# A change to a kernel

A Trainium2 kernel in Tile for eight cores. Each change is traced through the code before it is run; then its result is given, and at the end why.

## The inputs

From the reference program:

~~~python
kernel_name = 'mk_perceiver_d1_seqx_r2_0fbcc1'
~~~

The reference program's inputs, by name, type and shape, before any split over the cores:

~~~text
x: bfloat16 [1, 256, 512]
ctx_1024: bfloat16 [1, 25088, 512]
L0_xattn_Wk: bfloat16 [512, 512]
L0_xattn_Wv: bfloat16 [512, 512]
L0_xattn_bv: bfloat16 [512]
L0_xattn_Wq: bfloat16 [512, 512]
L0_xattn_bq: bfloat16 [512]
L0_xattn_Wo: bfloat16 [512, 512]
L0_xattn_bo: bfloat16 [512]
L0_attn_W1: bfloat16 [512, 512]
L0_attn_W2: bfloat16 [512, 512]
L0_attn_bias: bfloat16 [512]
L0_attn_embeddings_table: bfloat16 [21, 512]
L0_ffn_router_w: bfloat16 [8, 512]
L0_ffn_expert_bias: bfloat16 [8]
L0_ffn_w1: bfloat16 [8, 1024, 512]
L0_ffn_w3: bfloat16 [8, 1024, 512]
L0_ffn_w2: bfloat16 [8, 512, 1024]
L0_ffn_sw1: bfloat16 [2, 1024, 512]
L0_ffn_sw3: bfloat16 [2, 1024, 512]
L0_ffn_sw2: bfloat16 [2, 512, 1024]
~~~

## The kernel

This version passes the check below.

~~~python
import numpy as np
from concourse import mybir
import concourse.bass as bass
from concourse.masks import make_identity
BF = mybir.dt.bfloat16
F = mybir.dt.float32
U = mybir.dt.uint32
I32 = mybir.dt.int32
AF = mybir.ActivationFunctionType
ALU = mybir.AluOpType
AX = mybir.AxisListType
ENG = mybir.EngineType
G8 = [list(range(8))]
EIGHT = ("core_a", "core_b", "hbm")
EPS = 1e-5
KEYS = 3136
SCALE = 512.0 ** -0.5
OP, STAGE = 0, 1
TS = [0, 1, 2, 3, 4, 5, 6, 7, 12, 8, 9, 10, 11]
W = 36
def input_shard_spec():
    return {
        "ctx_1024": (None, EIGHT, None),
        "L0_xattn_Wo": (EIGHT, None),
        "L0_xattn_bo": (EIGHT,),
        "L0_ffn_w1": (None, EIGHT, None),
        "L0_ffn_w3": (None, EIGHT, None),
        "L0_ffn_w2": (None, None, EIGHT),
        "L0_ffn_sw1": (None, EIGHT, None),
        "L0_ffn_sw3": (None, EIGHT, None),
        "L0_ffn_sw2": (None, None, EIGHT),
    }
def _tables():
    t = np.zeros((8, 128, W + 256), np.float32)
    for r in range(8):
        t[r, :, 0:W] = (16 * r - 20 + np.arange(W) >= 0)[None, :]
        for f in range(64):
            d = 64 * r + f
            h, j, two = d // 256, (d % 256) // 2, d % 2
            t[r, j, W + (2 * h + two) * 64 + f] = 1.0
    return t
def kernel(tc, ins, outs):
    nc = tc.nc
    x = ins["x"]
    ctx = ins["ctx_1024"]
    out = outs[0]
    tab = nc.inline_tensor(_tables(), name="rank_tables")
    V, A, T, P_ = nc.vector, nc.scalar, nc.tensor, nc.gpsimd
    SY = mybir.DependencyInfo(mybir.DependencyClass.Sync, mybir.DependencyReason.DATA)
    def after(dma, on):
        tc.add_manual_dep(dma.ins, on.ins.name, SY, reason="keep the DMA queues short for an exchange")
    with (
        tc.sbuf_pool(name="c", bufs=1) as cp,
        tc.psum_pool(name="s", bufs=5) as ps,
        tc.psum_pool(name="o", bufs=2) as po,
        tc.psum_pool(name="m", bufs=1) as pm,
        tc.manual_schedule(),
    ):
        def sb(shape, dt, name, bufs=1):
            return cp.tile(shape, dt, name=name, bufs=bufs)
        def st():
            return ps.tile([128, 512], F, name="s")
        def mt():
            return pm.tile([128, 512], F, name="m")
        def bcopy(dst, src):
            V.tensor_scalar(dst.bitcast(U), src.bitcast(U), 0, None, op0=ALU.bitwise_or)
        def acopy(dst, src):
            A.copy(dst.bitcast(BF), src.bitcast(BF))
        wqs = ins["L0_xattn_Wq"][:, :].rearrange("(c p) d -> p c d", p=128)
        wq = [sb([128, 4, 256], BF, f"wq{h}") for h in range(2)]
        A.dma_start(out=wq[0][:], in_=wqs[:, :, 0:256])
        brow = sb([3, 512], BF, "brow")
        for i, nm_ in enumerate(("L0_xattn_bq", "L0_xattn_bv", "L0_attn_bias")):
            if i == 2:
                A.dma_start(out=wq[1][:], in_=wqs[:, :, 256:512])
            A.dma_start(out=brow[i : i + 1, :], in_=ins[nm_][:].unsqueeze(0))
        busy = sb([128, 512], BF, "busy")
        V.memset(busy[:], 1.0)
        warmup = po.tile([128, 512], F, name="o")
        def keep_clock(n):
            for _ in range(n):
                T.matmul(warmup[:], lhsT=busy[:, 0:128], rhs=busy[:], start=True, stop=True)
        keep_clock(6)
        idb = sb([128, 128], BF, "idb")
        make_identity(nc, idb[:])
        idf = sb([128, 128], F, "idf")
        make_identity(nc, idf[:])
        mean_w = sb([128, 128], BF, "mean_w")
        V.memset(mean_w[:], 1.0 / 512.0)
        ones = sb([128, 128], F, "ones")
        V.memset(ones[:], 1.0)
        onesb = sb([128, 128], BF, "onesb")
        V.memset(onesb[:], 1.0)
        mhalf = sb([32, 1], F, "mhalf")
        V.memset(mhalf[:], -0.5)
        ebz = sb([128, 8], BF, "ebz")
        V.memset(ebz[:], 0.0)
        ct = sb([128, 1024], BF, "ctxt")
        V.memset(ct[:], 0.0)
        vo_own = sb([128, 5, 64], BF, "vo_own")
        V.memset(vo_own[:, 4, :], 0.0)
        pr = sb([128, 2, 3328], BF, "pr")
        V.memset(pr[:, :, KEYS:], 0.0)
        warm = sb([1, 8], F, "warm")
        V.memset(warm[:], 1.0)
        A.activation(warm[:, 0:1], warm[:, 1:2], AF.Exp)
        iot = sb([128, 8], F, "iot")
        for e in range(8):
            P_.memset(iot[:, e : e + 1], float(e))
        pid = nc.sync.partition_id()
        xo = sb([32, 512], BF, "xo")
        nc.sync.dma_start(out=xo[:], in_=x[0, bass.ds(pid * 32, 32), :])
        wk = sb([128, 4, 512], BF, "wk")
        nc.sync.dma_start(out=wk[:], in_=ins["L0_xattn_Wk"][:, :].rearrange("(c p) d -> p c d", p=128))
        nc.sync.dma_start(out=ct[0:32, :], in_=ctx[0, 3072:3136, :].rearrange("(p two) d -> p (two d)", two=2))
        et = sb([21, 512], BF, "et")
        nc.sync.dma_start(out=et[:], in_=ins["L0_attn_embeddings_table"][:, :])
        rw = sb([8, 512], BF, "rw")
        nc.sync.dma_start(out=rw[:], in_=ins["L0_ffn_router_w"][:, :])
        cs = []
        def load_ctx(t):
            c = sb([128, 1024], BF, f"ctx{t}")
            cs.append(c)
            return nc.sync.dma_start(
                out=c[:], in_=ctx[0, 256 * t : 256 * t + 256, :].rearrange("(p two) d -> p (two d)", two=2)
            )
        for t in range(4):
            load_ctx(t)
        stt = sb([32, 6], F, "stt")
        mv = sb([32, 2], F, "mv")
        V.bn_stats(stt[:], xo[:])
        V.bn_aggr(mv[:], stt[:])
        rs0 = sb([32, 1], F, "rs0")
        ve0 = sb([32, 1], F, "ve0")
        V.tensor_scalar(ve0[:], mv[:, 1:2], EPS, None, op0=ALU.add)
        P_.tensor_tensor(rs0[:], ve0[:], mhalf[:], op=ALU.pow)
        xn = sb([32, 512], BF, "xn")
        wqT = sb([128, 2, 512], F, "wqT")
        def wq_transpose(h):
            pt = st()
            for c in range(4):
                T.transpose(pt[:, c * 128 : c * 128 + 128], wq[h][:, c, :].bitcast(F), idf[:])
            bcopy(wqT[:, h, :], pt[:])
        wq_transpose(0)
        V.tensor_scalar(xn[:], xo[:], mv[:, 0:1], rs0[:, 0:1], op0=ALU.subtract, op1=ALU.mult)
        wq_transpose(1)
        wqTb = wqT[:].bitcast(BF).rearrange("p h (e two) -> p h e two", two=2)
        pt = st()
        ptb = pt[:].bitcast(BF)
        for ci in range(4):
            h, two = ci // 2, ci % 2
            T.transpose(ptb[:, ci * 32 : ci * 32 + 32], xn[:, 256 * h + two : 256 * h + 256 : 2], idb[0:32, 0:32])
        xnT = sb([128, 4, 32], BF, "xnT")
        A.copy(xnT[:], ptb[:, 0:128].rearrange("p (c t) -> p c t", c=4))
        pt = st()
        ptb = pt[:].bitcast(BF)
        for c in range(4):
            T.transpose(ptb[:, c * 4 : c * 4 + 3], brow[:, c * 128 : c * 128 + 128], idb[0:3, 0:3])
        for ci in range(4):
            h, two = ci // 2, ci % 2
            T.transpose(ptb[:, 16 + ci * 4 : 19 + ci * 4], brow[:, 256 * h + two : 256 * h + 256 : 2], idb[0:3, 0:3])
        bcol = sb([128, 8, 3], F, "bcol")
        A.copy(bcol[:], ptb[:, 0:32].rearrange("p (c k) -> p c k", k=4)[:, :, 0:3])
        keep_clock(1)
        pq = mt()
        for m in range(4):
            for ci in range(4):
                h, two = ci // 2, ci % 2
                T.matmul(
                    pq[:, m * 32 : m * 32 + 32],
                    lhsT=wqTb[:, h, m * 128 : m * 128 + 128, two],
                    rhs=xnT[:, ci, :],
                    start=(ci == 0),
                    stop=(ci == 3),
                )
        qpT = sb([128, 4, 32], BF, "qpT")
        V.tensor_tensor(
            qpT[:],
            pq[:, 0:128].rearrange("p (m t) -> p m t", m=4),
            bcol[:, 0:4, 0:1].to_broadcast([128, 4, 32]),
            op=ALU.add,
        )
        bvb = sb([128, 4], BF, "bvb")
        V.tensor_copy(bvb[:], bcol[:, 0:4, 1])
        ctT = sb([128, 128], F, "ctT")
        pt = st()
        for h in range(2):
            for two in range(2):
                o = (2 * h + two) * 32
                T.transpose(
                    pt[:, o : o + 32], ct[0:32, two * 512 + 256 * h : two * 512 + 256 * h + 256].bitcast(F), idf[0:32, 0:32]
                )
        acopy(ctT[:], pt[:, 0:128])
        keep_clock(1)
        pq2 = mt()
        for ci in range(4):
            h, two = ci // 2, ci % 2
            for m in range(4):
                T.matmul(
                    pq2[:, ci * 32 : ci * 32 + 32],
                    lhsT=wk[:, m, 256 * h + two : 256 * h + 256 : 2],
                    rhs=qpT[:, m, :],
                    start=(m == 0),
                    stop=(m == 3),
                )
        qk_own = sb([128, 32, 4], BF, "qk_own")
        qk_ready = V.tensor_scalar(
            qk_own[:].rearrange("p t c -> p c t"), pq2[:, 0:128].rearrange("p (c t) -> p c t", c=4), SCALE, None, op0=ALU.mult
        )
        qk = sb([128, 8, 32, 4], BF, "qk")
        with tc.collective(replica_groups=G8, shared_outs=[qk[:]], sems=1) as cc:
            (r,) = cc.sems
            inc = cc.remote_dma_broadcast_einops(
                qk[:].rearrange("p r t c -> p r (t c)"), qk_own[:].rearrange("p t c -> p (t c)"), remote_sem=r,
                repeat="R p f -> S p R f",
            )
            cc.wait_inc(r, inc, acquire=[qk[:]])
        qkv = qk[:].rearrange("p r t c -> p (r t) c")
        for t in range(4, 12):
            d = load_ctx(t)
            if t == 4:
                after(d, qk_ready)
        xw = []
        for g in range(2):
            w = sb([W, 512], BF, f"xw{g}")
            if g == 0:
                nc.sync.dma_start(out=w[0:4, :], in_=x[0, bass.ds(((pid * 4 + 59) % 64) * 4, 4), :])
                nc.sync.dma_start(out=w[4:20, :], in_=x[0, bass.ds(((pid + 15) % 16) * 16, 16), :])
                nc.sync.dma_start(out=w[20:36, :], in_=x[0, bass.ds(pid * 16, 16), :])
            else:
                nc.sync.dma_start(out=w[:], in_=x[0, bass.ds(pid * 16 + 108, W), :])
            xw.append(w)
        rt = sb([128, W + 256], F, "rt")
        nc.sync.dma_start(out=rt[:], in_=tab[bass.ds(pid, 1), :, :].rearrange("o p f -> p (o f)"))
        wv = sb([128, 4, 512], BF, "wv")
        nc.sync.dma_start(out=wv[:], in_=ins["L0_xattn_Wv"][:, :].rearrange("(c p) d -> p c d", p=128))
        wo = sb([64, 512], BF, "wo")
        nc.sync.dma_start(out=wo[:], in_=ins["L0_xattn_Wo"][:, :])
        bo = sb([1, 64], BF, "bo")
        nc.sync.dma_start(out=bo[:], in_=ins["L0_xattn_bo"][:].unsqueeze(0))
        nc.sync.dma_start(out=ebz[0:1, :], in_=ins["L0_ffn_expert_bias"][:].unsqueeze(0))
        UO = [4, 0, 1, 2, 3]
        w13n, w2n = {}, {}
        def load_moe(u):
            w = sb([128, 2, 2, 512], BF, f"w13_{u}")
            first = None
            for k, (nm_, snm) in enumerate((("L0_ffn_w1", "L0_ffn_sw1"), ("L0_ffn_w3", "L0_ffn_sw3"))):
                src = ins[snm][0:2, :, :] if u == 4 else ins[nm_][2 * u : 2 * u + 2, :, :]
                d = nc.sync.dma_start(out=w[:, k], in_=src.rearrange("e p d -> p e d"))
                first = first or d
            w13n[u] = w
            w = sb([128, 4, 2, 128], BF, f"w2_{u}")
            src = ins["L0_ffn_sw2"][0:2, :, :] if u == 4 else ins["L0_ffn_w2"][2 * u : 2 * u + 2, :, :]
            for e in range(2):
                nc.sync.dma_start(out=w[:, :, e, :], in_=src[e].rearrange("(p i) k -> p i k", i=4))
            w2n[u] = w
            return first
        load_moe(4)
        load_moe(0)
        wa = []
        for nm_ in ("L0_attn_W1", "L0_attn_W2"):
            w = sb([128, 4, 512], BF, nm_)
            for h in range(2):
                nc.sync.dma_start(
                    out=w[:, 2 * h : 2 * h + 2, :],
                    in_=ins[nm_][256 * h : 256 * h + 256, :].rearrange("(j two) o -> j two o", two=2),
                )
            wa.append(w)
        load_moe(1)
        pt = st()
        ptb = pt[:].bitcast(BF)
        for ci in range(4):
            h, two = ci // 2, ci % 2
            T.transpose(ptb[:, ci * 32 : ci * 32 + 21], et[:, 256 * h + two : 256 * h + 256 : 2], idb[0:21, 0:21])
            T.transpose(ptb[:, 128 + ci * 8 : 136 + ci * 8], rw[:, 256 * h + two : 256 * h + 256 : 2], idb[0:8, 0:8])
        etT = sb([128, 4, 21], BF, "etT")
        A.copy(etT[:], ptb[:, 0:128].rearrange("p (c k) -> p c k", c=4)[:, :, 0:21])
        rwT = sb([128, 4, 8], BF, "rwT")
        A.copy(rwT[:], ptb[:, 128:160].rearrange("p (c k) -> p c k", c=4))
        etR = sb([128, 4, 20], BF, "etR")
        for k in range(20):
            P_.tensor_copy(etR[:, :, k : k + 1], etT[:, :, 20 - k : 21 - k])
        cT = {}
        def ctx_transpose(t):
            if t % 2 == 0:
                cT[t // 2] = sb([128, 2, 512], F, "k4", 8)
            dst = cT[t // 2][:, t % 2, :]
            pt = st()
            for h in range(2):
                for two in range(2):
                    o = (2 * h + two) * 128
                    T.transpose(
                        pt[:, o : o + 128], cs[t][:, two * 512 + 256 * h : two * 512 + 256 * h + 256].bitcast(F), idf[:]
                    )
            if t % 2 == 0:
                bcopy(dst, pt[:])
            else:
                acopy(dst, pt[:])
        nm = sb([128, 2, 8], F, "nm")
        cm = sb([128, 2, 8], F, "cm")
        ls = sb([128, 2, 8], F, "ls")
        def softmax_part(b, i, s_ap, k0, n):
            if i == 0:
                V.tensor_reduce(nm[:, b, 0:1], s_ap, axis=AX.X, op=ALU.max, negate=True)
            else:
                V.tensor_reduce(cm[:, b, i : i + 1], s_ap, axis=AX.X, op=ALU.max, negate=True)
                V.tensor_tensor(nm[:, b, i : i + 1], nm[:, b, i - 1 : i], cm[:, b, i : i + 1], op=ALU.min)
            A.activation(
                pr[:, b, k0 : k0 + n], s_ap, AF.Exp, bias=nm[:, b, i : i + 1], accum_out=ls[:, b, i : i + 1]
            )
        def scores(b, i):
            s = st()
            for t in range(2):
                v = cT[i][:, t, :].bitcast(BF).rearrange("j (h two p d) -> j h p two d", h=2, two=2, d=2)
                for ci in range(4):
                    T.matmul(
                        s[:, t * 256 : t * 256 + 256].rearrange("q (p two) -> q p two", two=2),
                        lhsT=qkv[:, 128 * b : 128 * b + 128, ci],
                        rhs=v[:, ci // 2, :, :, ci % 2],
                        start=(ci == 0),
                        stop=(ci == 3),
                    )
            softmax_part(b, i + 1, s[:], 512 * i, 512)
        fs = sb([128, 2, 8], F, "fs")
        fl = sb([128, 2, 8], F, "fl")
        stat = sb([128, 2, 2], F, "stat")
        def stats(b):
            A.activation(fs[:, b, 0:7], nm[:, b, 0:7], AF.Exp, bias=nm[:, b, 6:7], scale=-1.0)
            V.tensor_copy(stat[:, b, 0:1], nm[:, b, 6:7])
            return V.scalar_tensor_tensor(
                fl[:, b, 0:7], fs[:, b, 0:7], 1.0, ls[:, b, 0:7], op0=ALU.mult, op1=ALU.mult,
                accum_out=stat[:, b, 1:2],
            )
        def rescale(b, eng, chunks=(1, 2, 3, 4, 5, 0)):
            for i in chunks:
                k0, n = (3072, 64) if i == 0 else (512 * (i - 1), 512)
                eng.tensor_scalar(pr[:, b, k0 : k0 + n], pr[:, b, k0 : k0 + n], fs[:, b, i : i + 1], None, op0=ALU.mult)
        for t in range(4):
            ctx_transpose(t)
        s = st()
        v = ctT[:].bitcast(BF).rearrange("j (h two p d) -> j h p two d", h=2, two=2, d=2)
        for b in range(2):
            for ci in range(4):
                T.matmul(
                    s[:, b * 64 : b * 64 + 64].rearrange("q (p two) -> q p two", two=2),
                    lhsT=qkv[:, 128 * b : 128 * b + 128, ci],
                    rhs=v[:, ci // 2, :, :, ci % 2],
                    start=(ci == 0),
                    stop=(ci == 3),
                )
        for b in range(2):
            softmax_part(b, 0, s[:, b * 64 : b * 64 + 64], 3072, 64)
        scores(0, 0)
        ctx_transpose(4)
        ctx_transpose(5)
        scores(0, 1)
        ctx_transpose(6)
        ctx_transpose(7)
        scores(0, 2)
        ctx_transpose(8)
        ctx_transpose(9)
        scores(0, 3)
        ctx_transpose(10)
        ctx_transpose(11)
        scores(0, 4)
        scores(0, 5)
        stats(0)
        rescale(0, P_, (1, 2))
        pt = mt()
        ptb = pt[:].bitcast(BF)
        for m in range(4):
            T.transpose(ptb[:, m * 64 : m * 64 + 64], wo[:, m * 128 : m * 128 + 128], idb[0:64, 0:64])
        woT = sb([128, 4, 64], BF, "woT")
        A.copy(woT[:], ptb[:, 0:256].rearrange("p (m o) -> p m o", m=4))
        scores(1, 0)
        rescale(0, V, (3,))
        scores(1, 1)
        rescale(0, V, (4,))
        pw = mt()
        for c in range(4):
            for m in range(4):
                T.matmul(
                    pw[:, c * 64 : c * 64 + 64], lhsT=wv[:, m, c * 128 : c * 128 + 128], rhs=woT[:, m, :],
                    start=(m == 0), stop=(m == 3),
                )
        for m in range(4):
            T.matmul(pw[0:1, 256:320], lhsT=bvb[:, m : m + 1], rhs=woT[:, m, :], start=(m == 0), stop=False)
        T.matmul(pw[0:1, 256:320], lhsT=onesb[0:1, 0:1], rhs=bo[:], start=False, stop=True)
        A.copy(vo_own[:, 0:4, :], pw[:, 0:256].rearrange("p (c o) -> p c o", c=4))
        A.copy(vo_own[0:1, 4, :], pw[0:1, 256:320])
        vo = sb([128, 5, 8, 64], BF, "vo")
        with tc.collective(replica_groups=G8, shared_outs=[vo[:]], sems=1) as cc:
            (r,) = cc.sems
            inc = cc.remote_dma_broadcast_einops(vo[:], vo_own[:], remote_sem=r, repeat="R p c o -> S p c R o")
            cc.wait_inc(r, inc, acquire=[vo[:]])
        vov = vo[:].rearrange("p c r o -> p c (r o)")
        scores(1, 2)
        rtb = sb([128, W + 256], BF, "rtb")
        P_.tensor_copy(rtb[:], rt[:])
        selb = rtb[:, W : W + 256].rearrange("p (c f) -> p c f", c=4)
        xwT = []
        pt = mt()
        for g in range(2):
            ptb = pt[:, 256 * g : 256 * g + 256].bitcast(BF)
            for ci in range(4):
                h, two = ci // 2, ci % 2
                T.transpose(ptb[:, ci * W : ci * W + W], xw[g][:, 256 * h + two : 256 * h + 256 : 2], idb[0:W, 0:W])
            w = sb([128, 4, W], F, f"xwT{g}")
            src = ptb[:, 0 : 4 * W].rearrange("p (c t) -> p c t", c=4)
            if g == 0:
                V.tensor_tensor(w[:], src, rt[:, 0:W].unsqueeze(1).to_broadcast([128, 4, W]), op=ALU.mult)
            else:
                A.copy(w[:], src)
            xwT.append(w)
        OT = []
        for g in range(2):
            OT.append(sb([128, 148, 4], BF, f"OT{g}"))
        V.memset(OT[0][:, 0:20, :], 0.0)
        prf = pr[:].bitcast(F)
        pTs, oo = [], []
        pTt = []
        def p_transpose_part(b, g, eng):
            if g == 0:
                pTt.append(sb([128, 13, 128], F, "pT", 2))
                pTs.append(pTt[b][:].bitcast(BF).rearrange("p t (q two) -> p t q two", two=2))
                oo.append(po.tile([128, 512], F, name="o"))
            pT = pTt[b]
            n = 4 if g < 3 else 1
            pt = st()
            for k in range(n):
                t = 4 * g + k
                T.transpose(pt[:, k * 128 : k * 128 + 128], prf[:, b, 128 * t : 128 * t + 128], idf[:])
            eng(pT[:, 4 * g : 4 * g + n, :].rearrange("p t q -> p (t q)"), pt[:, 0 : n * 128])
        rescale(0, V, (5, 0))
        scores(1, 3)
        p_transpose_part(0, 0, bcopy)
        scores(1, 4)
        p_transpose_part(0, 1, bcopy)
        p_transpose_part(0, 3, acopy)
        scores(1, 5)
        p_transpose_part(0, 2, bcopy)
        stat_ready = stats(1)
        w13T, w2T = {}, {}
        copier = [acopy]
        def fillers():
            for i, u in enumerate(UO):
                dst = sb([128, 2, 512], F, "k4", 8)
                for k in range(2):
                    pt = st()
                    for h in range(2):
                        for e in range(2):
                            o = (2 * h + e) * 128
                            T.transpose(pt[:, o : o + 128], w13n[u][:, k, e, 256 * h : 256 * h + 256].bitcast(F), idf[:])
                    copier[0](dst[:, k, :], pt[:])
                    if k == 1:
                        w13T[u] = dst[:].bitcast(BF).rearrange(
                            "j k (h e q s d) -> j k h e q s d", h=2, e=2, s=2, d=2
                        )
                    yield
                if i % 2 == 0:
                    w2t = sb([128, 2, 512], F, "k4", 8)
                pt = st()
                for k in range(4):
                    T.transpose(
                        pt[:, k * 128 : k * 128 + 128], w2n[u][:, k].rearrange("p e k -> p (e k)").bitcast(F), idf[:]
                    )
                copier[0](w2t[:, i % 2, :], pt[:])
                w2T[u] = w2t[:, i % 2, :].bitcast(BF).rearrange("k (d s) -> k d s", s=2)
                yield
        fill = fillers()
        def FA(n=1):
            copier[0] = acopy
            for _ in range(n):
                next(fill, None)
        def FV(n=1):
            copier[0] = bcopy
            for _ in range(n):
                next(fill, None)
        alls = sb([128, 9, 4], F, "alls")
        V.tensor_copy(alls[:, 8, :], stat[:].rearrange("p b k -> p (b k)"))
        with tc.collective(replica_groups=G8, shared_outs=[alls[:, 0:8]], sems=1) as cc:
            (r,) = cc.sems
            inc = cc.remote_dma_broadcast_einops(
                alls[:, 0:8], stat[:].rearrange("p b k -> p (b k)"), remote_sem=r, repeat="R p f -> S p R f"
            )
            cc.wait_inc(r, inc, acquire=[alls[:, 0:8]])
        after(load_moe(2), stat_ready)
        load_moe(3)
        gm = sb([128, 2], F, "gm")
        ge = sb([128, 2, 9], F, "ge")
        gl = sb([128, 2, 8], F, "gl")
        lt = sb([128, 2], F, "lt")
        gq = sb([128, 2], F, "gq")
        gw = sb([128, 2, 128], F, "gw")
        gbc = sb([128, 256], F, "gbc")
        def o_part(b, c, ts=TS):
            for t in ts:
                for two in range(2):
                    src = cs[t] if t < 12 else ct
                    T.matmul(
                        oo[b][:, c * 128 : c * 128 + 128],
                        lhsT=src[:, two * 512 + 128 * c : two * 512 + 128 * c + 128],
                        rhs=pTs[b][:, t, :, two],
                        start=(t == 0 and two == 0), stop=(t == 11 and two == 1),
                    )
        def o_evac(b):
            V.tensor_tensor(
                OT[b][:, 20:148, :].rearrange("p t c -> p c t"),
                oo[b][:].rearrange("p (c t) -> p c t", c=4),
                gbc[:, b * 128 : b * 128 + 128].unsqueeze(1).to_broadcast([128, 4, 128]),
                op=ALU.mult,
            )
        rescale(1, V)
        o_part(0, 0)
        o_part(0, 1)
        p_transpose_part(1, 0, bcopy)
        V.tensor_reduce(gm[:], alls[:, 0:8].rearrange("p r (b k) -> p k b r", k=2)[:, 0], axis=AX.X, op=ALU.min)
        for b in range(2):
            A.activation(ge[:, b, :], alls[:, :, 2 * b], AF.Exp, bias=gm[:, b : b + 1], scale=-1.0)
            V.scalar_tensor_tensor(
                gl[:, b, :], ge[:, b, 0:8], 1.0, alls[:, 0:8, 2 * b + 1], op0=ALU.mult, op1=ALU.mult,
                accum_out=lt[:, b : b + 1],
            )
        A.activation(warm[:, 4:5], ge[0:1, 1, 8:9], AF.Silu)
        V.reciprocal(lt[:], lt[:])
        V.tensor_tensor(gq[:], lt[:], ge[:, :, 8], op=ALU.mult)
        for b in range(2):
            V.tensor_scalar(gw[:, b, :], ones[:], gq[:, b : b + 1], None, op0=ALU.mult)
        o_part(0, 2)
        p_transpose_part(1, 1, acopy)
        o_part(0, 3, TS[:7])
        pg = mt()
        for b in range(2):
            T.matmul(pg[:, b * 128 : b * 128 + 128], lhsT=gw[:, b, :], rhs=idf[:], start=True, stop=True)
        V.tensor_copy(gbc[:], pg[:, 0:256])
        o_part(0, 3, TS[7:])
        o_evac(0)
        def squares(xa, n, tag):
            sq = sb([128, 4, 2, n], BF, f"sq{tag}")
            A.activation(sq[:, :, 1, :], xa, AF.Square)
            V.tensor_copy(sq[:, :, 0, :], xa)
            return sq
        def moments(sq, n):
            pst = mt()
            for ci in range(4):
                T.matmul(
                    pst[:, 0 : 2 * n], lhsT=mean_w[:], rhs=sq[:, ci].rearrange("p k t -> p (k t)"),
                    start=(ci == 0), stop=(ci == 3),
                )
            return pst
        def normalize(xa, pst, n, xnout, tag):
            mm = sb([128, n], F, f"mm{tag}")
            va = sb([128, n], F, f"va{tag}")
            xc = sb([128, 4, n], F, f"xc{tag}")
            V.tensor_copy(mm[:], pst[:, 0:n])
            yield OP
            V.tensor_tensor(va[:], mm[:], mm[:], op=ALU.mult)
            yield OP
            V.tensor_tensor(va[:], pst[:, n : 2 * n], va[:], op=ALU.subtract)
            V.tensor_tensor(xc[:], xa, mm[:].unsqueeze(1).to_broadcast([128, 4, n]), op=ALU.subtract)
            yield OP
            V.tensor_scalar(va[:], va[:], 0.0, EPS, op0=ALU.max, op1=ALU.add)
            yield OP
            v = va[:]
            y = sb([128, n], F, f"nwy{tag}")
            a = sb([128, n], F, f"nwa{tag}")
            q = sb([128, n], F, f"nwb{tag}")
            z = sb([128, n], F, f"rs{tag}")
            V.tensor_scalar(y[:].bitcast(I32), v.bitcast(I32), -0.5, float(0x5F3759DF), op0=ALU.mult, op1=ALU.add)
            yield OP
            V.tensor_tensor(a[:], y[:], y[:], op=ALU.mult)
            yield OP
            V.tensor_tensor(a[:], a[:], v, op=ALU.mult)
            yield OP
            V.scalar_tensor_tensor(q[:], a[:], -10.0 / 3.0, a[:], op0=ALU.add, op1=ALU.mult)
            yield OP
            V.scalar_tensor_tensor(z[:], q[:], 5.0, y[:], op0=ALU.add, op1=ALU.mult)
            yield OP
            V.scalar_tensor_tensor(
                xnout, xc[:], 0.375, z[:].unsqueeze(1).to_broadcast([128, 4, n]), op0=ALU.mult, op1=ALU.mult
            )
            yield OP
        def run(g):
            while next(g, STAGE) != STAGE:
                pass
        def both(*gs):
            gs = list(gs)
            while gs:
                gs = [g for g in gs if next(g, STAGE) != STAGE]
        xgs = [None, None]
        def chain(g):
            Os = sb([128, W, 4], BF, f"Os{g}")
            otv = OT[g][:].rearrange("p t c -> p (t c)")
            win = bass.AP(otv.tensor, otv.offset, [list(otv.ap[0]), [64, 8], [1, 4 * W]])
            with tc.collective(replica_groups=G8, shared_outs=[Os[:]], shared_ins=[OT[g][:]], sems=1) as cc:
                (r,) = cc.sems
                inc = cc.remote_dma_broadcast_einops(
                    Os[:].rearrange("p t c -> p (t c)"), win, remote_sem=r, reduce="R p S f -> S p f", op=ALU.add
                )
                cc.wait_inc(r, inc, acquire=[Os[:]], acquire_for_writing=[OT[g][:]])
            yield STAGE
            mask = rtb[:, 0:W] if g == 0 else onesb[:, 0:W]
            px = mt()
            for mi in range(4):
                h, two = mi // 2, mi % 2
                for c in range(4):
                    T.matmul(
                        px[:, mi * W : mi * W + W], lhsT=vov[:, c, 256 * h + two : 256 * h + 256 : 2],
                        rhs=Os[:, :, c], start=(c == 0), stop=False,
                    )
                T.matmul(
                    px[:, mi * W : mi * W + W], lhsT=vov[:, 4, 256 * h + two : 256 * h + 256 : 2], rhs=mask,
                    start=False, stop=True,
                )
            x1 = sb([128, 4, W], F, f"x1{g}")
            V.tensor_tensor(x1[:], px[:, 0 : 4 * W].rearrange("p (c t) -> p c t", c=4), xwT[g][:], op=ALU.add)
            sq = squares(x1[:], W, f"a{g}")
            yield STAGE
            pst = moments(sq, W)
            xn1 = sb([128, 4, W], BF, f"xn1{g}")
            yield from normalize(x1[:], pst, W, xn1[:], f"a{g}")
            xr = sb([128, 4, 16], F, f"xr{g}")
            V.tensor_tensor(xr[:], x1[:, :, 20:W], bcol[:, 4:8, 2:3].to_broadcast([128, 4, 16]), op=ALU.add)
            yield STAGE
            prod = sb([128, 4, 16, 20], BF, "prod")
            x1v = xn1[:]
            wnd = bass.AP(x1v.tensor, x1v.offset, [list(x1v.ap[0]), [W, 4], [1, 16], [1, 20]])
            V.tensor_tensor(prod[:], wnd, etR[:].unsqueeze(2).to_broadcast([128, 4, 16, 20]), op=ALU.mult)
            yield OP
            hT = sb([128, 4, 16], F, f"hT{g}")
            V.tensor_reduce(hT[:], prod[:], axis=AX.X, op=ALU.add)
            hTb = sb([128, 4, 16], BF, f"hTb{g}")
            A.copy(hTb[:], hT[:])
            yield STAGE
            p2 = st()
            def proj(w, wt, src):
                for mi in range(4):
                    h, two = mi // 2, mi % 2
                    for ci in range(4):
                        T.matmul(
                            p2[:, mi * 16 : mi * 16 + 16],
                            lhsT=wt[:, ci, 256 * h + two : 256 * h + 256 : 2],
                            rhs=src[:, ci, :],
                            start=(w == 0 and mi == 0 and ci == 0),
                            stop=(w == 1 and ci == 3),
                            skip_group_check=True,
                        )
            proj(0, wa[0], xn1[:, :, 20:W])
            yield STAGE
            proj(1, wa[1], hTb[:])
            x2 = sb([128, 4, 16], F, f"x2{g}")
            V.tensor_tensor(x2[:], p2[:, 0:64].rearrange("p (c t) -> p c t", c=4), xr[:], op=ALU.add)
            sq = squares(x2[:], 16, f"b{g}")
            yield STAGE
            pst = moments(sq, 16)
            xs = sb([128, 2, 16, 4], BF, f"xs{g}")
            A.copy(xs[:, 1].rearrange("p t c -> p c t"), x2[:])
            yield from normalize(x2[:], pst, 16, xs[:, 0].rearrange("p t c -> p c t"), f"b{g}")
            xg = sb([128, 2, 8, 16, 4], BF, f"xg{g}")
            with tc.collective(replica_groups=G8, shared_outs=[xg[:]], sems=1) as cc:
                (r,) = cc.sems
                inc = cc.remote_dma_broadcast_einops(
                    xg[:].rearrange("p k r t c -> p k r (t c)"), xs[:].rearrange("p k t c -> p k (t c)"), remote_sem=r,
                    repeat="R p k f -> S p k R f",
                )
                cc.wait_inc(r, inc, acquire=[xg[:]])
            xgs[g] = xg
            yield STAGE
        ys = [None, None]
        def up(g, u):
            gt = st()
            for k in range(2):
                for s2 in range(2):
                    for ci in range(4):
                        T.matmul(
                            gt[:, (2 * k + s2) * 128 : (2 * k + s2) * 128 + 128],
                            lhsT=w13T[u][:, k, ci // 2, :, :, s2, ci % 2].rearrange("j e q -> j (e q)"),
                            rhs=xgs[g][:, 0].rearrange("p r t c -> p (r t) c")[:, :, ci],
                            start=(ci == 0), stop=(ci == 3),
                        )
            sg = sb([128, 2, 128], BF, "sg", 3)
            A.activation(sg[:], gt[:, 0:256].rearrange("p (s t) -> p s t", s=2), AF.Silu)
            return gt, sg
        def up_split(g, u):
            gts = [st(), st()]
            sgs = []
            for s2 in range(2):
                for k in range(2):
                    for ci in range(4):
                        T.matmul(
                            gts[s2][:, k * 128 : k * 128 + 128],
                            lhsT=w13T[u][:, k, ci // 2, :, :, s2, ci % 2].rearrange("j e q -> j (e q)"),
                            rhs=xgs[g][:, 0].rearrange("p r t c -> p (r t) c")[:, :, ci],
                            start=(ci == 0), stop=(ci == 3),
                        )
                sg = sb([128, 128], BF, "sgs", 2)
                A.activation(sg[:], gts[s2][:, 0:128], AF.Silu)
                sgs.append(sg)
            return gts, sgs
        def act_split(g, u, gts, sgs, cb, hh):
            for s2 in range(2):
                sc = sb([128, 128], BF, "scs", 2)
                V.tensor_tensor(sc[:], sgs[s2][:], cb[:, u, :], op=ALU.mult)
                yield OP
                V.tensor_tensor(hh[:, s2, :], gts[s2][:, 128:256], sc[:], op=ALU.mult)
                yield OP
        def act(g, u, gt, sg, cb, hh):
            if u < 4:
                sc = sb([128, 2, 128], BF, "sc", 3)
                V.tensor_tensor(sc[:], sg[:], cb[:, u : u + 1, :].to_broadcast([128, 2, 128]), op=ALU.mult)
                yield OP
                sg = sc
            V.tensor_tensor(hh[:], gt[:, 256:512].rearrange("p (s t) -> p s t", s=2), sg[:], op=ALU.mult)
            yield OP
        def hidden():
            return sb([128, 2, 128], BF, "hh", 4)
        def down(g, u, hh, only=None):
            for s2 in range(2) if only is None else (only,):
                for n in range(2):
                    T.matmul(
                        ys[g][n], lhsT=hh[:, s2, :], rhs=w2T[u][:, 256 * n : 256 * n + 256, s2],
                        start=(u == 4 and s2 == 0 and (n == 0 or g == 1)), stop=(u == 3 and s2 == 1),
                        skip_group_check=True,
                    )
        def finish_half(g, res):
            yb = sb([128, 512], BF, f"yb{g}")
            ybv = yb[:].rearrange("q (p i) -> q i p", i=4)
            A.copy(ybv[:, 0:2, :], ys[g][0].rearrange("q (i p) -> q i p", i=2))
            V.tensor_copy(ybv[:, 2:4, :], ys[g][1].rearrange("q (i p) -> q i p", i=2))
            ysum = sb([128, 64], BF, f"ysum{g}")
            with tc.collective(replica_groups=G8, shared_outs=[ysum[:]], shared_ins=[yb[:]], sems=1) as cc:
                (r,) = cc.sems
                inc = cc.remote_dma_broadcast_einops(
                    ysum[:], yb[:], remote_sem=r, reduce="R p (S f) -> S p f", op=ALU.add, sizes={"S": 8}
                )
                cc.wait_inc(r, inc, acquire=[ysum[:]], acquire_for_writing=[yb[:]])
            yield STAGE
            yo = sb([128, 64], BF, f"yo{g}")
            V.tensor_tensor(yo[:], ysum[:], res[:], op=ALU.add)
            fin = sb([128, 8, 64], BF, f"fin{g}")
            with tc.collective(replica_groups=G8, shared_outs=[fin[:]], sems=1) as cc:
                (r,) = cc.sems
                inc = cc.remote_dma_broadcast_einops(fin[:], yo[:], remote_sem=r, repeat="R p f -> S p R f")
                cc.wait_inc(r, inc, acquire=[fin[:]])
            nc.sync.dma_start(out=out[0, 128 * g : 128 * g + 128, :], in_=fin[:].rearrange("p r f -> p (r f)"))
            yield STAGE
        def moe(g):
            xv = xgs[g][:, 0].rearrange("p r t c -> p (r t) c")
            pl = mt()
            for ci in range(4):
                T.matmul(pl[:, 0:8], lhsT=xv[:, :, ci], rhs=rwT[:, ci, :], start=(ci == 0), stop=False)
            T.matmul(pl[:, 0:8], lhsT=onesb[:], rhs=ebz[:], start=False, stop=True)
            lg = sb([128, 8], F, f"lg{g}")
            V.tensor_copy(lg[:], pl[:, 0:8])
            yield OP
            mx = sb([128, 8], F, f"mx{g}")
            mi_ = sb([128, 8], U, f"mi{g}")
            mif = sb([128, 2], F, f"mif{g}")
            cw = sb([128, 8], F, f"cw{g}")
            c2 = sb([128, 8], F, f"c2{g}")
            rws = sb([128, 2], F, f"rws{g}")
            df = sb([128, 2], F, f"df{g}")
            V.max(mx[:], lg[:])
            yield OP
            V.tensor_tensor(df[:, 0:1], mx[:, 0:1], mx[:, 1:2], op=ALU.subtract)
            A.activation(df[:, 1:2], df[:, 0:1], AF.Tanh, scale=0.5)
            V.max_index(mi_[:], mx[:], lg[:])
            yield OP
            V.tensor_copy(mif[:], mi_[:, 0:2])
            yield OP
            g4 = up(g, 4)
            g0 = up(g, 0)
            V.tensor_scalar(rws[:, 0:1], df[:, 1:2], 0.5, 0.5, op0=ALU.mult, op1=ALU.add)
            V.tensor_scalar(rws[:, 1:2], df[:, 1:2], -0.5, 0.5, op0=ALU.mult, op1=ALU.add)
            yield OP
            V.tensor_scalar(cw[:], iot[:], mif[:, 0:1], rws[:, 0:1], op0=ALU.is_equal, op1=ALU.mult)
            V.tensor_scalar(c2[:], iot[:], mif[:, 1:2], rws[:, 1:2], op0=ALU.is_equal, op1=ALU.mult)
            yield OP
            V.tensor_tensor(cw[:], cw[:], c2[:], op=ALU.add)
            yield OP
            cwl = sb([128, 8, 64], BF, f"cwl{g}")
            V.tensor_copy(cwl[:], cw[:].unsqueeze(2).to_broadcast([128, 8, 64]))
            yield OP
            h4 = hidden()
            yield from act(g, 4, *g4, None, h4)
            yield STAGE
            if g == 1:
                g1 = up(g, 1)
            pc = mt()
            for u in range(4):
                T.matmul(
                    pc[:, u * 128 : u * 128 + 128],
                    lhsT=cwl[:, 2 * u : 2 * u + 2, :].rearrange("p e k -> p (e k)"), rhs=idb[:], start=True, stop=True,
                )
            cb = sb([128, 4, 128], BF, f"cb{g}")
            A.copy(cb[:], pc[:].rearrange("p (u t) -> p u t", u=4))
            ya = po.tile([128, 512], F, name="o")
            ys[g] = [ya[:, 0:256], st()[:, 0:256]] if g else [ya[:, 0:256], ya[:, 256:512]]
            if g == 0:
                g1 = up(g, 1)
            down(g, 4, h4)
            h0 = hidden()
            yield from act(g, 0, *g0, cb, h0)
            yield STAGE
            g2 = up(g, 2)
            down(g, 0, h0)
            h1 = hidden()
            yield from act(g, 1, *g1, cb, h1)
            yield STAGE
            pr2 = mt()
            for ci in range(4):
                T.matmul(
                    pr2[:, 0:64], lhsT=xgs[g][:, 1].rearrange("p r t c -> p (r t) c")[:, :, ci], rhs=selb[:, ci, :],
                    start=(ci == 0), stop=(ci == 3),
                )
            res = sb([128, 64], F, f"res{g}")
            A.copy(res[:], pr2[:, 0:64])
            g3 = (up_split if g else up)(g, 3)
            down(g, 1, h1)
            h2 = hidden()
            yield from act(g, 2, *g2, cb, h2)
            yield STAGE
            down(g, 2, h2)
            h3 = hidden()
            yield from (act_split if g else act)(g, 3, *g3, cb, h3)
            yield STAGE
            down(g, 3, h3, 0)
            down(g, 3, h3, 1)
            yield from finish_half(g, res)
        def step(g, n):
            for _ in range(n):
                next(g)
        c0, c1 = chain(0), chain(1)
        run(c0)
        p_transpose_part(1, 3, acopy)
        p_transpose_part(1, 2, bcopy)
        A.copy(OT[1][:, 0:20, :], OT[0][:, 128:148, :])
        o_part(1, 0)
        o_part(1, 1)
        run(c0)
        o_part(1, 2, TS[:6])
        run(c0)
        o_part(1, 2, TS[6:])
        o_part(1, 3)
        o_evac(1)
        run(c1)
        FA(2)
        run(c0)
        run(c0)
        FA()
        run(c0)
        FV()
        FA()
        step(c0, 6)
        run(c1)
        FA()
        both(c0, c1)
        FA(3)
        FV()
        m0, m1 = moe(0), moe(1)
        both(m0, c1)
        run(c1)
        FA()
        both(m0)
        FV()
        run(c1)
        FA()
        run(m0)
        FA()
        both(m0, c1)
        FA(9)
        run(m0)
        run(m0)
        run(m1)
        run(m0)
        for _ in m1:
            pass
~~~

## The check

Each version is built for the chip and then run in the instruction-level simulator with its race detector on. The run must end, and the outputs must be finite and agree with the reference within bounds. A version can fail by a data race, a semaphore race, a deadlock, NaN or inf, wrong values, a read of memory that it has not written, or a refusal by the build. The simulator fills memory that was never written with NaN and refuses most reads of bytes that still belong to an earlier tile. Tile gives a tile its slot at its first write; tiles of one tag take their slots in the order in which the code first writes them, while other ready work may be reordered; a deadlock over slots is found when the kernel is built. The race detector takes semaphore waits and drains, with what follows from them, as order. Queue order serves between TensorE's matmuls and transposes, except in the row-tile case below; on another engine it does not order a compute instruction's write after an earlier compute instruction's read, whatever the distance. It also counts as data races, when nothing orders them, two engines on one PSUM bank and 32-partition quadrant, reads included; two matmuls from different row tiles of one tiling mode into one bank and quadrant; and two Pool instructions in which different Q7 cores both read or both write the same 16 partitions, the cores being counted from each operand's start partition. A wait on an engine's compute instruction covers its earlier compute instructions. Most reads of SBUF or PSUM bytes last written under another tensor's name are refused, padding included.

## Change 1, to the kernel above

~~~diff
--- before.py
+++ after.py
@@ -600,7 +600,7 @@
                 cc.wait_inc(r, inc, acquire=[Os[:]], acquire_for_writing=[OT[g][:]])
             yield STAGE
             mask = rtb[:, 0:W] if g == 0 else onesb[:, 0:W]
-            px = mt()
+            px = st()
             for mi in range(4):
                 h, two = mi // 2, mi % 2
                 for c in range(4):
@@ -627,10 +627,9 @@
             wnd = bass.AP(x1v.tensor, x1v.offset, [list(x1v.ap[0]), [W, 4], [1, 16], [1, 20]])
             V.tensor_tensor(prod[:], wnd, etR[:].unsqueeze(2).to_broadcast([128, 4, 16, 20]), op=ALU.mult)
             yield OP
-            hT = sb([128, 4, 16], F, f"hT{g}")
-            V.tensor_reduce(hT[:], prod[:], axis=AX.X, op=ALU.add)
             hTb = sb([128, 4, 16], BF, f"hTb{g}")
-            A.copy(hTb[:], hT[:])
+            with nc.allow_low_precision("operand of a bf16 matmul, summed in fp32"):
+                V.tensor_reduce(hTb[:], prod[:], axis=AX.X, op=ALU.add)
             yield STAGE
             p2 = st()
             def proj(w, wt, src):
@@ -786,7 +785,7 @@
             yield STAGE
             if g == 1:
                 g1 = up(g, 1)
-            pc = mt()
+            pc = st()
             for u in range(4):
                 T.matmul(
                     pc[:, u * 128 : u * 128 + 128],
@@ -807,7 +806,7 @@
             h1 = hidden()
             yield from act(g, 1, *g1, cb, h1)
             yield STAGE
-            pr2 = mt()
+            pr2 = st()
             for ci in range(4):
                 T.matmul(
                     pr2[:, 0:64], lhsT=xgs[g][:, 1].rearrange("p r t c -> p (r t) c")[:, :, ci], rhs=selb[:, ci, :],
@@ -847,27 +846,23 @@
         FA(2)
         run(c0)
         run(c0)
-        FA()
+        FA(3)
         run(c0)
-        FV()
-        FA()
-        step(c0, 6)
         run(c1)
         FA()
         both(c0, c1)
-        FA(3)
-        FV()
+        FA(4)
+        run(c1)
+        run(c1)
+        run(c1)
         m0, m1 = moe(0), moe(1)
         both(m0, c1)
-        run(c1)
         FA()
         both(m0)
-        FV()
-        run(c1)
         FA()
         run(m0)
-        FA()
-        both(m0, c1)
+        FA(2)
+        run(m0)
         FA(9)
         run(m0)
         run(m0)
~~~

### Trace

1. Hunks in order.
 - `px = mt()` becomes `px = st()`: tag "m" (1 slot) to tag "s" (5 slots).
 - `hT` and its `A.copy` go; `V.tensor_reduce` writes bf16 `hTb` directly, inside `nc.allow_low_precision`.
 - `pc` goes from "m" to "s".
 - `pr2` goes from "m" to "s".
 - Driver tail: `step(c0, 6)` is removed, filler calls are regrouped (all FA now), c1's stages 4 to 6 run before `moe(0)`, and c1's stage 7 pairs with m0's first stage.

2. `hTb`. Does the Vector output in bf16 change the value, or break a rule? The old path summed to fp32 and rounded once in `A.copy`. The Trainium skill gives VectorE fp32 compute internally, so the reduce rounds once on the write. The destination is SBUF, where a 2-byte output is legal; `prod` is the same operand as before. The reader is `proj(1, wa[1], hTb[:])` on TensorE, with `hTb` tracked under its own name. The wrapper states the low-precision permission that the builder would ask for; its definition is not printed, so that rests on its name. Nothing else read `hT`.

3. Filler counts. There are 5 units of 3 steps in order UO = 4,0,1,2,3.
 - FA(2): u4 k0, k1. FA(3): u4 w2, u0 k0, k1. FA(): u0 w2. FA(4): u1 k0, k1, w2 and u2 k0. That is 10 before `moe(0)`, the old count too.
 - m0 stage 1 needs `w13T[4]` and `w13T[0]`: present. FA(): u2 k1 (11). Stage 2 needs `w13T[1]` and `w2T[4]`: present.
 - FA(): u2 w2 (12). Stage 3 needs `w13T[2]`, `w2T[0]`: present. FA(2): u3 k0, k1 (14). Stage 4 needs `w13T[3]`, `w2T[1]`: present. FA(9) supplies u3 w2 (15), read in stage 6.
 Every dictionary key exists before use. Tag "k4" sees 6 `cT` tiles plus 8 filler tiles in the old order, so its 8 slots turn over as before.

4. Slots of "s" (5 banks).
 - `px` is written, then read by the `x1` add in the same stage: one live tile.
 - c0's `p2` lives from stage 5 to stage 6 across FA(3), whose `pt` tiles are each copied out at once: two live.
 - m0: `g0`, `pc`, then `g0`, `g1`, then `g2`, `pr2`, `g3`: at most three.
 - m1 stage 2: `g0`, `g1`, `pc`; then `ys[1][1]` takes a slot after `cb` has read `pc`. Stage 4: `ys`, `g2`, `pr2`, and two tiles of `up_split`: five at most, with `res` reading `pr2` early.
 No more than five are live in code order, so "s" does not block itself.

5. Accumulation in the moved tiles. `px` runs four groups one after another, each with `start=(c == 0)`; the skill says first_mm clears bits and not data, so finished groups keep their sums. `pc` has four single-matmul groups; `pr2` has one. All columns read (144, 512, 64) are written. Each live tile has its own bank, and Tile orders the engines' accesses within a tile and at slot reuse, so no second engine is on the bank unordered.

6. Order of collectives. The code order was and is xg of c0, xg of c1, ysum of m0. Each has its own `cc.sems`; the increments and waits are untouched. m1 reads `xgs[1]` after c1 stage 7. Closed.

7. Slots of "m" (1 bank). Remaining users in the tail: `moments` (`pst`) and `pl`. Does any interleaving open two of them at once?
 - `both(m0, c1)`: the first `next(m0)` writes `pl` and emits `V.tensor_copy(lg[:], pl[:, 0:8])` before its yield. Only then does c1 call `moments(sq, 16)`. `pl` has had its last reader in code order, so this pair is sound. m0 asks for no other "m" tile in stage 1.
 - `both(c0, c1)`: before this call c0 has finished stage 6 and c1 stage 2. The old driver had already advanced c0 by six OPs with `step(c0, 6)`; the new one enters with c0 at the top of stage 7.

8. That `both(c0, c1)` by hand.
 - Trip 1, c0: `pst = moments(sq, 16)` writes the only "m" bank, the `xs` copy is issued, then `V.tensor_copy(mm[:], pst[:, 0:n])`, yield OP.
 - Trip 1, c1: `pst = moments(sq, W)` calls `mt()` and its first matmul needs the "m" slot. Then V gets `mm` of c1 from that new tile, yield OP.
 - Trip 2: c0 `va = mm*mm`; c1 `va = mm*mm`.
 - Trip 3, c0: `V.tensor_tensor(va[:], pst[:, n : 2 * n], va[:], op=ALU.subtract)`. This is the last read of c0's `pst`.
 So the slot's release hangs on c0's trip 3 on Vector, while c1's trip 1 has already placed a Vector read of the second tile in front of it.

9. Does that close into a cycle? Vector is strict FIFO in the skill's account. In code order its queue holds: c0 `mm`, c1 `mm`, c0 `va`, c1 `va`, c0 subtract. c1 `mm` waits for c1's moments matmul; the matmul waits for the slot; the slot waits for c0's subtract; the subtract sits behind c1 `mm`. That is a cycle.
 Could the scheduler lift c0's two Vector operations over c1 `mm`? They depend only on c0, so free reordering would dissolve it. The whole kernel is inside `tc.manual_schedule()`, however, whose name says that the written order is kept; its definition is not printed. In the old code six steps of c0 went past the trip-3 read before c1 took "m" for `px`, and no old pair needed two "m" tiles at once.

10. Remaining places. m0 stages 2 to 6 use no "m". m1's `pl` comes after all moments. Tag "o" takes `ya` of m0 and m1 after both evacuations of `oo`, as before. Tag "prod" has one buffer, and c0's reduce precedes c1's multiply in code.

11. Weighing. Values, key order, "s" slots and collectives hold. The one fault found is two `pst` tiles interleaved on a one-slot tag. With written order kept it is certain and met at build, as a slot deadlock. The doubt is whether ready Vector work may pass, in which case nothing else fails. The forecast is a deadlock.

Verdict before the run: it deadlocks (chance of passing: 27 in 100).

### Result

The version deadlocked.

~~~text
concourse.bass_interp.DeadlockException: Deadlock detected!
Tile m_1156 (needed by I-1157, InstMatmult from kernel.py::546) is waiting for a slot of tag 'm' (without tag= or offset=, a tile's tag is its name) of pool 'm' (bufs=1); all of that tag's slots are held by m_1145.
If the tiles on a line above must be live at the same time, raise bufs= for their tag or give some of them another tag.
Core 0, ins I-1158, InstMatmult from kernel.py::546 deadlocked waiting for instruction I-1157, InstMatmult from kernel.py::546 to start in instruction I-1158
Core 0, ins I-1159, InstMatmult from kernel.py::546 deadlocked waiting for instruction I-1158, InstMatmult from kernel.py::546 to start in instruction I-1159
Core 0, ins I-1165, InstTensorCopy from kernel.py::555 deadlocked waiting for instruction I-1160, InstMatmult from kernel.py::546 to complete in instruction I-1165
Core 0, ins I-1166, InstTensorTensor from kernel.py::557 deadlocked waiting for instruction I-1165, InstTensorCopy from kernel.py::555 to start in instruction I-1166
Core 0, ins I-1167, InstTensorTensor from kernel.py::557 deadlocked waiting for instruction I-1165, InstTensorCopy from kernel.py::555 to complete in instruction I-1167
Core 0, ins I-1167, InstTensorTensor from kernel.py::557 deadlocked waiting for instruction I-1166, InstTensorTensor from kernel.py::557 to start in instruction I-1167
Core 0, ins I-1168, InstTensorTensor from kernel.py::559 deadlocked waiting for instruction I-1166, InstTensorTensor from kernel.py::557 to complete in instruction I-1168
Core 0, ins I-1168, InstTensorTensor from kernel.py::559 deadlocked waiting for instruction I-1167, InstTensorTensor from kernel.py::557 to start in instruction I-1168
Core 0, ins I-1169, InstTensorTensor from kernel.py::560 deadlocked wa
~~~

## Trying a fix

Steps 8 and 9 found this: m_1156 is chain 1's `pst`, its matmul I-1157 waits on m_1145, chain 0's `pst`, and I-1165 is chain 1's `mm` copy. Removing `step(c0, 6)` set it off. Chain 0's third-trip read must be emitted before `both`; three steps suffice.

~~~diff
--- before.py
+++ after.py
@@ -849,4 +849,5 @@
         FA(3)
         run(c0)
+        step(c0, 3)
         run(c1)
         FA()
~~~

After three steps chain 0's last `pst` read stands on Vector before anything of chain 1's stages 2 and 3, so the "m" slot frees without waiting on them. Seven operations remain for `both`. The later pair, `pl` with chain 1's second `pst`, emits the `lg` copy first. Filler counts and "s" tiles stay as traced, five at most. What remains is a fault that the deadlock hid, perhaps in the `hTb` reduce or the moved tiles; none appears. Chance of passing: 90 in 100.

The patched version passed the check.

The run confirms that issuing chain 0's last `pst` read first ends the deadlock; the patched version was not run on a chip. It cures the fault for the check and gives up pairing three of chain 0's steps with chain 1. "must be emitted before `both`" is false: after two steps, chain 0's first turn inside `both` issues that read before chain 1 calls `moments`. Giving one `pst` a slot of "s" is another place to mend.

## Why change 1 failed

The deciding rule is that a slot is held until its tile's last reader, and that Vector keeps the written order here; the message and the code give it. Before the change, six steps of c0 carried it past the subtract before c1 took "m" for `px`, so the one slot never had to serve two open tiles.

On a chip. The build stops while the instructions are being ordered, so no program exists and nothing reaches a chip.

The trace in hindsight. The forecast was right. Steps 8 and 9 decided it: the two `pst` tiles on a one-slot tag, and the Vector read of the second placed before the last read of the first. The recount agrees: 10 fillers before `moe(0)` before and after the change, 15 in all, 8 filler tiles of "k4", and at most five live "s" tiles.

Step 9 guessed from the name `tc.manual_schedule()` that written order is kept; the message bears it out, since Vector instructions there wait for the one before them to start. Step 2 likewise rested on the name `allow_low_precision`; the patched version keeps that line and passes, so that doubt is closed for the check. The run showed no second fault.

To carry over. When interleaved generators are regrouped under a manually ordered schedule, list for each pair the tiles of one tag that both open, and count them against the slots of the tag. Where they exceed the slots, check that the last read of the tile whose slot is to be reused does not stand behind an instruction that waits for the new tile, on its own engine or on an engine whose work that read needs.
